# A change to a kernel

A Trainium2 kernel in raw Bass. Each change is traced through the code before it is run; then its result is given, and at the end why.

## The inputs

The reference program's inputs, by name, type and shape:

~~~text
x: float32 [128, 32, 256]
ctx_1024: float32 [128, 257, 256]
L0_xattn_Wq: float32 [256, 256]
L0_xattn_bq: float32 [256]
L0_xattn_Wk: float32 [256, 256]
L0_xattn_bk: float32 [256]
L0_xattn_Wv: float32 [256, 256]
L0_xattn_bv: float32 [256]
L0_xattn_Wo: float32 [256, 256]
L0_xattn_bo: float32 [256]
L0_attn_in_w: float32 [512, 256]
L0_attn_in_b: float32 [512]
L0_attn_conv_w: float32 [512, 1, 3]
L0_attn_conv_b: float32 [512]
L0_attn_x_proj_w: float32 [80, 512]
L0_attn_x_proj_b: float32 [80]
L0_attn_dt_w: float32 [512, 64]
L0_attn_dt_b: float32 [512]
L0_attn_A_log: float32 [512, 16]
L0_attn_D_param: float32 [512]
L0_attn_out_w: float32 [256, 512]
L0_attn_out_b: float32 [256]
L0_ffn_w_gate: float32 [1024, 256]
L0_ffn_w_up: float32 [1024, 256]
L0_ffn_w_down: float32 [256, 1024]
~~~

## The kernel

This version passes the check below. Parts that the changes do not touch are left out, as marked.

~~~python
import concourse.bass as bass
from concourse import mybir
from contextlib import ExitStack
SEQS, LEN, DIM, KEYS = 128, 32, 256, 257
INNER, STATES, RANK, HIDDEN = 512, 16, 64, 1024
P = 128
BLOCKS = 8
TOK = SEQS * LEN // BLOCKS
BSEQ = SEQS // BLOCKS
GROUPS = TOK // P
GSEQ = P // LEN
HALVES = DIM // P
TILES = INNER // P
KT = HIDDEN // P
CHUNK = 2
CPT = STATES // CHUNK
SLOTS = TILES * CPT
BG = 4
EPS = 1e-5
MAGIC = 12582912.0
SCALE = DIM ** -0.5
XROWS = RANK + STATES
PAIRED = (1, 4, 7)
A, B, C, D, E, F = range(6)
DT_BANK = (D, E, F, D)
CAP = 60.0
RING = 4
LEAD = {"scalar": 1, "gpsimd": 1, "vector": 0, "tensor": -1}
def _agenda():
    post = [(1, "y_last", 0), (2, "out_proj", 0), (3, "out_proj", 1), (3, "x2", 0), (4, "x2", 1), (4, "stats3", 0),
            (5, "norm3", 0), (7, "x_max", 0), (7, "scale_x", 0), (8, "round_x", 0), (8, "x_turn", 0),
            (9, "x_evac", 0)]
    for g in range(GROUPS):
        at = 10 + 4 * g
        post += [(at, "up", 2 * g), (at, "tanh", 2 * g), (at + 1, "gate", 2 * g),
                 (at + 1, "up", 2 * g + 1), (at + 1, "tanh", 2 * g + 1), (at + 2, "gate", 2 * g + 1),
                 (at + 2, "h_max", g), (at + 3, "scale_h", g), (at + 4, "round_h", g), (at + 4, "h_turn", g),
                 (at + 5, "h_evac", g), (at + 6, "down", g), (at + 7, "finish", g)]
    pre = [(1, "stats1", 0), (2, "norm1", 0), (4, "key_bias", 0), (4, "turn1", 0), (5, "evac1", 0),
           (5, "query", 0), (6, "q_evac", 0)]
    for g in range(GROUPS):
        at = 7 + 2 * g
        pre += [(at, "score", g), (at + 1, "s_max", g), (at + 1, "exp", g), (at + 1, "last_key", g),
                (at + 2, "p_turn", g), (at + 2, "p_sum", g), (at + 2, "p_evac", g), (at + 3, "attend", g),
                (at + 3, "z_evac", g), (at + 4, "z_turn", g), (at + 4, "zt_evac", g)]
    pre += [(18, "attn_out", 0), (18, "attn_out", 1), (18, "x1", 0), (19, "x1", 1), (19, "stats2", 0),
            (20, "norm2", 0), (22, "turn2", 0), (22, "evac2", 0)]
    for m, (a, b, c) in enumerate(((22, 23, 23), (23, 23, 24), (24, 24, 25), (24, 25, 25))):
        pre += [(a, "mix_in", m), (b, "h_evac_u", m), (c, "conv", m)]
    pre += [(24, "tanh_u", 0), (25, "silu", 0), (26, "tanh_u", 1), (26, "silu", 1), (27, "x_proj", 0),
            (27, "x_dbl", 0), (28, "dt", 0), (28, "cap", 0), (29, "softplus", 0), (29, "delta", 0),
            (29, "b_load", 0), (29, "b_load", 1), (30, "b_load", 2), (30, "dt", 1), (30, "cap", 1),
            (31, "softplus", 1), (31, "b_load", 3), (31, "delta", 1)]
    return {slot: [("post", p, g) for t, p, g in post if min(t, SLOTS - 1) == slot] +
                  [("pre", p, g) for t, p, g in sorted(pre, key=lambda e: e[0]) if t == slot]
            for slot in range(SLOTS)}
AGENDA = _agenda()
def perceiver_layer(nc, t, out):
    f32, bf16 = mybir.dt.float32, mybir.dt.bfloat16
    ALU, ACT, AX = mybir.AluOpType, mybir.ActivationFunctionType, mybir.AxisListType
    ctx = ExitStack()
    with ctx:
        def sb(name, shape, dt=f32):
            return ctx.enter_context(nc.sbuf_tensor(name, shape, dt))
        per_block = {}
        def sem(name, per):
            s = ctx.enter_context(nc.semaphore(name))
            per_block[id(s)] = (s, per)
            return s
        def reach(eng, s, block, count):
            value = block * per_block[id(s)][1] + count
            if not isinstance(value, int) or value > 0:
                eng.wait_ge(s, value)
        def after(eng, s, block, count):
            if count > 0:
                reach(eng, s, block, count)
        ident = sb("ident", [P, P])
        ident_b = sb("ident_b", [P, P], bf16)
        own_seq = sb("own_seq", [P, GSEQ])
# ... lines 80 to 101 left out
        pw = sb("pw", [P, GROUPS])
        x_in = [sb(f"x_in{i}", [P, GROUPS, DIM]) for i in range(2)]
        res = sb("res", [P, GROUPS, DIM])
        u = [sb(f"u{i}", [P, TILES, TOK]) for i in range(2)]
        delta = sb("delta", [P, TILES, TOK])
        w = sb("w", [P, TILES, TOK])
        brep = sb("brep", [P, STATES, TOK])
        y = sb("y", [P, TILES, TOK])
        decay = [sb(f"decay{i}", [P, CHUNK, BSEQ, LEN]) for i in range(2)]
        state = [sb(f"state{i}", [P, CHUNK, TOK]) for i in range(RING)]
        keys_t = [sb(f"keys_t{i}", [P, GSEQ, HALVES, KEYS]) for i in range(2)]
        keys_n = sb("keys_n", [P, GSEQ, 2, DIM])
        keys_l = sb("keys_l", [GSEQ, DIM])
        xn_t = sb("xn_t", [P, HALVES, TOK])
        q_t = sb("q_t", [P, HALVES, TOK])
        xn = sb("xn", [P, GROUPS, DIM])
        z_t = xn[:, :, :].rearrange("p g d -> p (g d)").rearrange("p (h t) -> p h t", h=HALVES)
        probs = [sb(f"probs{i}", [P, KEYS]) for i in range(2)]
        p_last = sb("p_last", [P, GSEQ])
        p_t = sb("p_t", [P, 2, P])
        pl_t = sb("pl_t", [GSEQ, P])
        z = sb("z", [P, DIM])
        h_pad = [sb(f"h_pad{i}", [P, BSEQ, LEN + 2]) for i in range(2)]
        tanh_u = q_t
        x_dbl = sb("x_dbl", [XROWS, TOK])
        junk = z
        xq_t = sb("xq_t", [P, HALVES, TOK], bf16)
        sg = sb("sg", [P, HIDDEN])
        hid = sb("hid", [P, HIDDEN])
        hq = sb("hq", [P, HIDDEN], bf16)
        xn3 = hid[:, :].rearrange("p (g d) -> p g d", g=GROUPS)
        xq = hq[:, :].rearrange("p (g d) -> p g d", g=GROUPS)
        hq_t = sb("hq_t", [P, KT, P], bf16)
        raw = [sb(f"raw{k}", [P, GROUPS, 6]) for k in range(3)]
        mv = [sb(f"mv{k}", [P, GROUPS, 2]) for k in range(3)]
        ve = [sb(f"ve{k}", [P, GROUPS]) for k in range(3)]
        rstd = [sb(f"rstd{k}", [P, GROUPS]) for k in range(3)]
# ... lines 139 to 149 left out
        hm = sb("hm", [P, GROUPS])
        ht = sb("ht", [P, GROUPS])
        hr = sb("hr", [P, GROUPS])
        sh = sb("sh", [P, GROUPS])
        beta = sb("beta", [P, GROUPS])
        wait_v = sb("wait_v", [P, 1])
        wait_p = sb("wait_p", [P, 1])
        hs = sb("hs", [P, GROUPS])
        hs127 = sb("hs127", [P, GROUPS])
        acc = ctx.enter_context(nc.psum_tensor("acc", [P, 2, TOK], f32))
        bank = ctx.enter_context(nc.psum_tensor("bank", [P, 6, TOK], f32))
        turned = bank[:, C, :].bitcast(bf16)
        stage = brep[:, :, :].rearrange("p n t -> p (n t)")
# ... lines 163 to 179 left out
        prep_p = sem("prep_p", 0)
# ... lines 181 to 191 left out
        rstd_ready = [sem(f"rstd_ready{k}", 1) for k in range(3)]
        xn_ready = [sem(f"xn_ready{k}", GROUPS) for k in range(3)]
# ... lines 194 to 204 left out
        probs_ready = sem("probs_ready", GROUPS)
        rsum_ready = sem("rsum_ready", GROUPS)
        p_last_ready = sem("p_last_ready", GROUPS)
        p_turned = sem("p_turned", GROUPS)
# ... lines 209 to 226 left out
        delta_ready = sem("delta_ready", TILES)
        w_done = sem("w_done", TILES)
        decay_ready = sem("decay_ready", SLOTS)
        input_ready = sem("input_ready", SLOTS)
        scan_done = sem("scan_done", SLOTS)
# ... lines 232 to 249 left out
        hid_ready = sem("hid_ready", 2 * GROUPS)
# ... lines 251 to 260 left out
        block = ctx.enter_context(nc.Block())
        def slots(engine, j, pre, scan, post):
            for slot in range(SLOTS):
                at = slot + LEAD[engine]
                if at < 0 and post:
                    yield "chunk", j - 2, at + SLOTS
                if 0 <= at < SLOTS and scan:
                    yield "chunk", j - 1, at
                if at >= SLOTS and pre:
                    yield "chunk", j, at - SLOTS
                for stage, part, g in AGENDA[slot]:
                    if stage == "post" and post:
                        yield part, j - 2, g
                    if stage == "pre" and pre:
                        yield part, j, g
        def phases(phase, eng):
            phase(0, 0, True, False, False)
            phase(1, 1, True, True, False)
            with eng.Fori(1, BLOCKS // 2) as i:
                phase(2 * i, 0, True, True, True)
                phase(2 * i + 1, 1, True, True, True)
            phase(BLOCKS, 0, False, True, True)
            phase(BLOCKS + 1, 1, False, False, True)
        @block.sync
        def _(sp):
            sp.dma_start(ident[:, :], t["ident"]).then_inc(w_loaded, 16)
            sp.dma_start(own_seq[:, :], t["own_seq"]).then_inc(w_loaded, 16)
            sp.dma_start(wq_s, t["Wq"]).then_inc(w_loaded, 16)
            sp.dma_start(wk_s, t["Wk"]).then_inc(w_loaded, 16)
            sp.dma_start(wv_s, t["Wv"]).then_inc(w_loaded, 16)
            sp.dma_start(o_w[:, :, :], t["WoT"]).then_inc(w_loaded, 16)
            for i, n in enumerate(("bq", "bk", "bv")):
                sp.dma_start(bias_s[:, i, :], t[n]).then_inc(w_loaded, 16)
            sp.dma_start(vo_row[:, :], t["bo"].partition_broadcast(P)).then_inc(w_loaded, 16)
            sp.dma_start(ob_row[:, :], t["out_b"].partition_broadcast(P)).then_inc(w_loaded, 16)
            sp.dma_start(in_w[:, :, :], t["in_wT"]).then_inc(w_loaded, 16)
            sp.dma_start(xp_w[:, :, :], t["x_proj_wT"]).then_inc(w_loaded, 16)
            sp.dma_start(dt_w[:, :], t["dt_wT"]).then_inc(w_loaded, 16)
            sp.dma_start(out_w[:, :, :], t["out_wT"]).then_inc(w_loaded, 16)
            sp.dma_start(cols[:, 0:7, :], t["cols"]).then_inc(w_loaded, 16)
            sp.dma_start(neg_a[:, :, :], t["A_log"]).then_inc(w_loaded, 16)
            sp.dma_start(xp_b[:, :], t["x_proj_b"]).then_inc(w_loaded, 16)
            sp.dma_start(ffn_f[0], t["w_gateT"]).then_inc(f_loaded, 16)
            sp.dma_start(ffn_f[1], t["w_upT"]).then_inc(f_loaded, 16)
            sp.dma_start(ffn_f[2], t["w_downT0"]).then_inc(f_loaded, 16)
            sp.dma_start(ffn_f[3], t["w_downT1"]).then_inc(f_loaded, 16)
            def phase(j, par, pre, scan, post):
                def load_keys_t(g):
                    reach(sp, scores_done, j, g - 1)
                    sp.dma_start(keys_t[g % 2][:, :, :, :], t["keys_t"][j * GROUPS + g])\
                        .then_inc(keys_t_loaded[g % 2], 16)
                def load_keys_n(g):
                    reach(sp, z_done, j, g)
                    sp.dma_start(keys_n[:, :, :, :], t["keys_n"][j * GROUPS + g]).then_inc(keys_n_loaded, 16)
                    sp.dma_start(keys_l[:, :], t["keys_l"][j * GROUPS + g]).then_inc(keys_n_loaded, 16)
                if pre:
                    reach(sp, x1_stored, j - 2, 16)
                    sp.dma_start(x_in[par][:, :, :], t["x"][j]).then_inc(x_loaded, 16)
                if pre:
                    load_keys_t(0)
                    load_keys_t(1)
                    load_keys_n(0)
                    load_keys_t(2)
                    load_keys_n(1)
                    load_keys_t(3)
                    load_keys_n(2)
                    load_keys_n(3)
                    reach(sp, res_biased[1], j, 1)
                    sp.dma_start(t["x1_scratch"][j], x_in[par][:, :, :]).then_inc(x1_stored, 16)
                    reach(sp, x_dbl_ready, j, 1)
                    reach(sp, b_loaded[BG - 1], j - 1, 16)
                    sp.dma_start(t["b_scratch"], x_dbl[RANK:XROWS, :]).then_inc(b_stored, 16)
                if post:
                    reach(sp, out_ready, j - 2, GROUPS)
                    sp.dma_start(out[j - 2], res[:, :, :]).then_inc(out_stored, 16)
                    reach(sp, out_stored, j - 2, 16)
                if scan:
                    reach(sp, x1_stored, j - 1, 16)
                    sp.dma_start(res[:, :, :], t["x1_scratch"][j - 1]).then_inc(res_loaded, 16)
            phases(phase, sp)
            sp.wait_ge(out_stored, 16 * BLOCKS)
            sp.wait_ge(x1_stored, 16 * BLOCKS)
            sp.wait_ge(b_stored, 16 * BLOCKS)
        @block.gpsimd
        def _(pool):
            nc.gpsimd.memset(ones, 1.0).then_inc(prep_p, 1)
            nc.gpsimd.memset(eps4[:, :], EPS).then_inc(prep_p, 1)
            nc.gpsimd.memset(magic[:, :], MAGIC).then_inc(prep_p, 1)
            nc.gpsimd.memset(pw[:, :], -0.5).then_inc(prep_p, 1)
            for i in range(2):
                nc.gpsimd.memset(h_pad[i][:, :, :], 0.0).then_inc(prep_p, 1)
                nc.gpsimd.memset(decay[i][:, :, :, :], 0.0).then_inc(prep_p, 1)
            pool.wait_ge(prep_p, 8)
            pool.wait_ge(w_ready, 1)
            def norm(k, block_, src, dst):
                reach(pool, moments_ready[k], block_, GROUPS)
                nc.gpsimd.tensor_tensor(ve[k][:, :], mv[k][:, :, 1], eps4[:, :], ALU.add).then_inc(var_ready[k], 1)
                reach(pool, var_ready[k], block_, 1)
                nc.gpsimd.tensor_tensor(rstd[k][:, :], ve[k][:, :], pw[:, :], ALU.pow).then_inc(rstd_ready[k], 1)
                reach(pool, rstd_ready[k], block_, 1)
                nc.gpsimd.tensor_tensor(wait_p[:, :], pw[:, 0:1], pw[:, 0:1], ALU.add)
                for g in range(GROUPS):
                    nc.gpsimd.tensor_scalar(dst[:, g, :], src[:, g, :], mv[k][:, g, 0:1], rstd[k][:, g:g + 1],
                                            ALU.subtract, ALU.mult).then_inc(xn_ready[k], 1)
            def add_row(k, block_, x, row):
                nc.gpsimd.tensor_tensor(x[:, :, :], x[:, :, :], row[:, :].unsqueeze(1).to_broadcast((P, GROUPS, DIM)),
                                        ALU.add).then_inc(res_biased[k], 1)
            def phase(j, par, pre, scan, post):
                for part, b, g in slots("gpsimd", j, pre, scan, post):
                    if part == "chunk":
                        m, c = divmod(g, CPT)
                        if c == 0:
                            reach(pool, w_done, b, m + 1)
                        if m == 0:
                            reach(pool, b_loaded[c * CHUNK * BG // STATES], b, 16)
                        reach(pool, summed, b, g - RING + 1)
                        nc.gpsimd.tensor_tensor(
                            state[g % RING][:, :, :],
                            w[:, m, :].unsqueeze(1).to_broadcast((P, CHUNK, TOK)),
                            brep[:, c * CHUNK:(c + 1) * CHUNK, :], ALU.mult).then_inc(input_ready, 1)
                    elif part == "norm3":
                        norm(2, b, res, xn3)
                    elif part == "norm1":
                        norm(0, b, x_in[par], xn)
                        reach(pool, xn_ready[0], b, GROUPS)
                        add_row(0, b, x_in[par], vo_row)
                    elif part == "norm2":
                        norm(1, b, x_in[par], xn)
                        reach(pool, xn_ready[1], b, GROUPS)
                        add_row(1, b, x_in[par], ob_row)
                    elif part == "last_key":
                        reach(pool, probs_ready, b, g + 1)
                        if g >= 1:
                            reach(pool, p_turned, b, g)
                        nc.gpsimd.tensor_tensor(p_last[:, :], own_seq[:, :],
                                                probs[g % 2][:, KEYS - 1:KEYS].to_broadcast((P, GSEQ)),
                                                ALU.mult).then_inc(p_last_ready, 1)
            phases(phase, pool)
        @block.scalar
        def _(act):
            act.wait_ge(w_loaded, 16 * 18)
            nc.scalar.activation(neg_a[:, :, :], neg_a[:, :, :], ACT.Exp).then_inc(prep_a, 1)
            act.wait_ge(prep_a, 1)
            nc.scalar.activation(neg_a[:, :, :], neg_a[:, :, :], ACT.Copy, scale=-1.0).then_inc(prep_a, 1)
            act.wait_ge(w_ready, 1)
            act.wait_ge(prep_p, 8)
            def phase(j, par, pre, scan, post):
                for part, b, g in slots("scalar", j, pre, scan, post):
                    if part == "chunk":
                        m, c = divmod(g, CPT)
                        if c == 0:
                            reach(act, delta_ready, b, m + 1)
                        reach(act, scan_done, b, g - 1)
                        d = delta[:, m, :].rearrange("p (q l) -> p q l", l=LEN)[:, :, 1:LEN]
                        for i in range(CHUNK):
                            n = c * CHUNK + i
                            last = nc.scalar.activation(decay[g % 2][:, i, :, 1:LEN], d, ACT.Exp,
                                                        scale=neg_a[:, m, n:n + 1])
                        last.then_inc(decay_ready, 1)
                    elif part == "scale_x":
                        reach(act, alphas_ready, b, 3)
                        for i in range(GROUPS):
                            nc.scalar.activation(xn3[:, i, :], xn3[:, i, :], ACT.Identity, bias=magic[:, 0:1],
                                                 scale=sx[:, i:i + 1]).then_inc(x_scaled, 1)
                    elif part == "x_evac":
                        reach(act, xq_turned, b, 1)
                        nc.scalar.activation(xq_t[:, :, :].rearrange("p h t -> p (h t)"), turned,
                                             ACT.Copy).then_inc(xq_t_ready, 1)
                    elif part == "tanh":
                        reach(act, gate_done, b, g + 1)
                        after(act, hid_ready, b, g - 1)
                        nc.scalar.activation(sg[:, g % 2 * TOK:(g % 2 + 1) * TOK], bank[:, A, :], ACT.Tanh,
                                             scale=ag[:, g // 2:g // 2 + 1]).then_inc(gate_tanh, 1)
                    elif part == "scale_h":
                        reach(act, hscale_ready, b, g + 1)
                        nc.scalar.activation(hid[:, :], hid[:, :], ACT.Identity, bias=magic[:, 0:1],
                                             scale=sh[:, g:g + 1]).then_inc(h_scaled, 1)
                    elif part == "h_evac":
# ... lines 439 to 453 left out
                    elif part == "exp":
# ... lines 455 to 458 left out
                        nc.scalar.activation(probs[g % 2][:, :], bank[:, D, 0:KEYS], ACT.Exp,
                                             bias=ebias[:, g:g + 1], scale=SCALE,
                                             accum_out=esum[:, g:g + 1]).then_inc(probs_ready, 1)
                    elif part == "p_evac":
                        reach(act, p_turned, b, g + 1)
# ... lines 464 to 507 left out
                    elif part == "softplus":
                        lo, hi = (0, 3) if g == 0 else (3, 4)
                        reach(act, capped, b, hi)
                        nc.scalar.activation(w[:, lo:hi, :], w[:, lo:hi, :], ACT.Exp).then_inc(exp_done, 1)
                        reach(act, exp_done, b, g + 1)
                        nc.scalar.activation(w[:, lo:hi, :], w[:, lo:hi, :], ACT.Ln, bias=1.0).then_inc(log_ready, 1)
            phases(phase, act)
        @block.vector
        def _(dve):
            link_count = [0]
            def link(ins):
                link_count[0] += 1
                ins.then_inc(prep_v, 1)
                dve.wait_ge(prep_v, link_count[0])
            dve.wait_ge(w_loaded, 16 * 18)
            dve.wait_ge(prep_p, 8)
            nc.vector.tensor_copy(ident_b[:, :], ident[:, :])
            for i in range(2):
                nc.vector.tensor_scalar(bk_rep[:, i, :], ones, bias_s[:, 1, i:i + 1], None, ALU.mult)
                nc.vector.tensor_scalar(bv_rep[:, i, :], ones, bias_s[:, 2, i:i + 1], None, ALU.mult)
            link(nc.vector.tensor_tensor(cols[:, TAP_B, :], cols[:, TAP1, :], cols[:, IN_B, :], ALU.mult))
            link(nc.vector.tensor_tensor(cols[:, TAP_B, :], cols[:, TAP_B, :], cols[:, CONV_B, :], ALU.add))
# ... lines 530 to 550 left out
            for i, q, n in parts:
                link(nc.vector.tensor_scalar(ffn_f[i], ffn_f[i], inv_s[:, n:n + 1], MAGIC, ALU.mult, ALU.add))
                link(nc.vector.tensor_scalar(ffn_f[i], ffn_f[i], MAGIC, 1.0, ALU.subtract, ALU.min))
                link(nc.vector.tensor_scalar(q, ffn_f[i], -1.0, None, ALU.max))
            nc.vector.tensor_scalar(ffn_s[:, :], ffn_s[:, :], 1.0 / 127.0, None, ALU.mult).then_inc(w_ready, 1)
            dve.wait_ge(w_ready, 1)
            dve.wait_ge(prep_a, 2)
            def phase(j, par, pre, scan, post):
                def stats(k, block_, x):
                    for i in range(GROUPS):
                        nc.vector.bn_stats(raw[k][:, i, :], x[:, i, :]).then_inc(stats_done[k], 1)
                    reach(dve, stats_done[k], block_, GROUPS)
                    nc.vector.memset(wait_v[:, :], 0.0)
                    for i in range(GROUPS):
                        nc.vector.bn_aggr(mv[k][:, i, :], raw[k][:, i, :]).then_inc(moments_ready[k], 1)
                for part, b, g in slots("vector", j, pre, scan, post):
                    if part == "chunk":
                        m, c = divmod(g, CPT)
                        reach(dve, decay_ready, b, g + 1)
                        reach(dve, input_ready, b, g + 1)
                        st = state[g % RING][:, :, :]
                        flat = st.rearrange("p c t -> p (c t)")
                        nc.vector.tensor_tensor_scan(flat, decay[g % 2][:, :, :, :].rearrange("p c q l -> p (c q l)"),
                                                     flat, 0.0, ALU.mult, ALU.add).then_inc(scan_done, 1)
                        if c in PAIRED:
                            reach(dve, scan_done, b, g + 1)
                            nc.vector.tensor_tensor(st[:, 0, :], st[:, 0, :], st[:, 1, :], ALU.add).then_inc(paired, 1)
                        if c == 1 and m:
                            done = m - 1
                            reach(dve, summed, b, (done + 1) * CPT)
                            reach(dve, mixed, b - 1, 2)
                            nc.vector.scalar_tensor_tensor(y[:, done, :], u[1 - par][:, done, :],
                                                           cols[:, D_SKIP, done:done + 1], acc[:, done % 2, :],
                                                           ALU.mult, ALU.add).then_inc(y_ready, 1)
                    elif part == "x2":
                        reach(dve, mixed, b, g + 1)
                        if g == 0:
                            reach(dve, res_loaded, b, 16)
                        r = res[:, 2 * g:2 * g + 2, :].rearrange("p g d -> p (g d)")
                        nc.vector.tensor_tensor(r, bank[:, A + g, :], r, ALU.add).then_inc(x2_ready, 1)
                    elif part == "stats3":
                        reach(dve, x2_ready, b, 2)
                        stats(2, b, res)
                    elif part == "x_max":
                        reach(dve, xn_ready[2], b, GROUPS)
                        nc.vector.tensor_reduce(amx[:, :], xn3[:, :, :], AX.X, ALU.max, apply_absolute_value=True)\
                            .then_inc(xmax_done, 1)
                        reach(dve, xmax_done, b, 1)
                        nc.vector.tensor_scalar(amx[:, :], amx[:, :], 1e-5, None, ALU.max).then_inc(xclip_done, 1)
                        reach(dve, xclip_done, b, 1)
# ... lines 601 to 605 left out
                        reach(dve, xinv_done, b, 1)
                        nc.vector.tensor_scalar(sx[:, :], iax[:, :], 127.0, None, ALU.mult).then_inc(alphas_ready, 1)
                        reach(dve, alphas_ready, b, 2)
                        nc.vector.tensor_tensor(hs[:, :], ag[:, :], au[:, :], ALU.mult).then_inc(alphas_ready, 1)
                        nc.vector.scalar_tensor_tensor(hs127[:, :], ag[:, :], 127.0, au[:, :], ALU.mult, ALU.mult)\
                            .then_inc(alphas_ready, 1)
                        reach(dve, alphas_ready, b, 5)
                    elif part == "round_x":
                        reach(dve, x_scaled, b, GROUPS)
                        nc.vector.tensor_scalar(xq[:, :, :], xn3[:, :, :], MAGIC, 127.0, ALU.subtract, ALU.min)\
                            .then_inc(xq_ready, 1)
                    elif part == "gate":
                        reach(dve, gate_tanh, b, g + 1)
                        half = slice(g % 2 * TOK, (g % 2 + 1) * TOK)
                        nc.vector.scalar_tensor_tensor(sg[:, half], sg[:, half], 1.0, bank[:, A, :],
                                                       ALU.add, ALU.mult).then_inc(gated, 1)
                        reach(dve, gated, b, g + 1)
                        reach(dve, up_done, b, g + 1)
                        after(dve, hq_ready, b, g // 2)
                        nc.vector.tensor_tensor(hid[:, half], sg[:, half], bank[:, B, :], ALU.mult)\
                            .then_inc(hid_ready, 1)
                    elif part == "h_max":
                        reach(dve, hid_ready, b, 2 * g + 2)
                        nc.vector.tensor_reduce(hm[:, g:g + 1], hid[:, :], AX.X, ALU.max, apply_absolute_value=True)\
                            .then_inc(hmax_done, 1)
                        reach(dve, hmax_done, b, g + 1)
                        nc.vector.tensor_scalar(ht[:, g:g + 1], hm[:, g:g + 1], hs[:, g:g + 1], 1e-5,
                                                ALU.mult, ALU.max).then_inc(hclip_done, 1)
                        reach(dve, hclip_done, b, g + 1)
                        nc.vector.reciprocal(hr[:, g:g + 1], ht[:, g:g + 1]).then_inc(hinv_done, 1)
# ... lines 636 to 638 left out
                        nc.vector.tensor_scalar(sh[:, g:g + 1], hr[:, g:g + 1], hs127[:, g:g + 1], None,
                                                ALU.mult).then_inc(hscale_ready, 1)
                    elif part == "round_h":
                        reach(dve, h_scaled, b, g + 1)
# ... lines 643 to 645 left out
                    elif part == "finish":
                        reach(dve, down_done, b, g + 1)
                        reach(dve, beta_ready, b, g + 1)
                        nc.vector.scalar_tensor_tensor(res[:, g, :], bank[:, C, 0:DIM], beta[:, g:g + 1],
                                                       res[:, g, :], ALU.mult, ALU.add).then_inc(out_ready, 1)
                    elif part == "y_last":
                        reach(dve, summed, b, SLOTS)
                        nc.vector.scalar_tensor_tensor(y[:, TILES - 1, :], u[par][:, TILES - 1, :],
                                                       cols[:, D_SKIP, TILES - 1:TILES], acc[:, 1, :],
                                                       ALU.mult, ALU.add).then_inc(y_ready, 1)
                    elif part == "stats1":
                        reach(dve, x_loaded, b, 16)
                        stats(0, b, x_in[par])
                    elif part == "stats2":
                        reach(dve, x1_ready, b, 2)
                        stats(1, b, x_in[par])
                    elif part == "key_bias":
                        reach(dve, xn_ready[0], b, GROUPS)
                        for i in range(GROUPS):
                            reach(dve, kb_part, b, i)
                            nc.vector.scalar_tensor_tensor(junk[:, :], xn[:, i, :], 1.0, kb_row[:, :],
                                                           ALU.mult, ALU.mult, accum_out=kb[:, i:i + 1])\
                                .then_inc(kb_part, 1)
# ... lines 669 to 672 left out
                    elif part == "s_max":
# ... lines 674 to 679 left out
                            .then_inc(nmax_done, 1)
                        reach(dve, nmax_done, b, g + 1)
                        nc.vector.scalar_tensor_tensor(ebias[:, one], kb[:, one], SCALE, nmx[:, one],
                                                       ALU.mult, ALU.add).then_inc(ebias_ready, 1)
                    elif part == "p_sum":
                        reach(dve, probs_ready, b, g + 1)
                        nc.vector.reciprocal(rsum[:, g:g + 1], esum[:, g:g + 1]).then_inc(rsum_ready, 1)
                    elif part == "x1":
                        reach(dve, attn_done, b, g + 1)
                        if g == 0:
                            reach(dve, res_biased[0], b, 1)
                        r = x_in[par][:, 2 * g:2 * g + 2, :].rearrange("p g d -> p (g d)")
                        nc.vector.tensor_tensor(r, bank[:, D + g, :], r, ALU.add).then_inc(x1_ready, 1)
                    elif part == "conv":
                        ug = u[par][:, g, :].rearrange("p (q l) -> p q l", l=LEN)
                        reach(dve, h_ready, b, g + 1)
                        for i, (tap, at) in enumerate(((TAP0, 0), (TAP2, 2))):
                            reach(dve, conv_done, b, 2 * g + i)
                            nc.vector.scalar_tensor_tensor(ug, h_pad[g % 2][:, :, at:at + LEN], cols[:, tap, g:g + 1],
                                                           ug, ALU.mult, ALU.add).then_inc(conv_done, 1)
                    elif part == "silu":
                        reach(dve, tanh_done, b, g + 1)
                        uh = u[par][:, 2 * g:2 * g + 2, :].rearrange("p m t -> p (m t)")
                        nc.vector.scalar_tensor_tensor(uh, tanh_u[:, :, :].rearrange("p m t -> p (m t)"), 1.0, uh,
                                                       ALU.add, ALU.mult).then_inc(u_ready, 1)
                    elif part == "cap":
                        lo, hi = (0, 3) if g == 0 else (3, 4)
                        for m in range(lo, hi):
                            reach(dve, dt_done, b, m + 1)
                            reach(dve, input_ready, b - 1, (m + 1) * CPT)
                            nc.vector.tensor_scalar(w[:, m, :], bank[:, DT_BANK[m], :], cols[:, DT_B, m:m + 1],
                                                    CAP, ALU.add, ALU.min).then_inc(capped, 1)
                    elif part == "delta":
                        lo, hi = (0, 3) if g == 0 else (3, 4)
                        reach(dve, log_ready, b, g + 1)
                        for m in range(lo, hi):
                            reach(dve, decay_ready, b - 1, (m + 1) * CPT)
                            nc.vector.scalar_tensor_tensor(delta[:, m, :], bank[:, DT_BANK[m], :],
                                                           cols[:, DT_B, m:m + 1], w[:, m, :],
                                                           ALU.add, ALU.max).then_inc(delta_ready, 1)
                        for m in range(lo, hi):
                            reach(dve, delta_ready, b, m + 1)
                            nc.vector.tensor_tensor(w[:, m, :], delta[:, m, :], u[par][:, m, :], ALU.mult)\
                                .then_inc(w_done, 1)
            phases(phase, dve)
        @block.tensor
        def _(pe):
            def mm(o, l, r, first=True, last=True):
                return nc.tensor.matmul(o, l, r, start=first, stop=last)
            pe.wait_ge(w_loaded, 16 * 18)
# ... lines 730 to 747 left out
            pe.wait_ge(w_ready, 1)
            def phase(j, par, pre, scan, post):
                for part, b, g in slots("tensor", j, pre, scan, post):
                    if part == "chunk":
# ... lines 752 to 830 left out
                    elif part == "p_turn":
# ... lines 832 to 834 left out
                        for k in range(2):
                            nc.tensor.transpose(bank[:, E, k * P:(k + 1) * P], probs[g % 2][:, k * P:(k + 1) * P],
                                                ident[:, :])
                        mm(bank[0:GSEQ, E, 2 * P:3 * P], p_last[:, :], ident[:, :]).then_inc(p_turned, 1)
                    elif part == "attend":
                        reach(pe, p_t_ready, b, g + 1)
# ... lines 841 to 893 left out
    def rows(m, parts):
        return m.reshape(parts, P, -1).transpose(1, 0, 2)
    def col(v):
        return v.reshape(TILES, P).T
    conv = a["L0_attn_conv_w"].reshape(INNER, 3)
    own = (np.arange(P)[:, None] // LEN == np.arange(GSEQ)[None, :]).astype(np.float32)
    down = rows(a["L0_ffn_w_down"].T, KT)
# ... lines 901 to 923 left out
def kernel(**inputs):
# ... lines 925 to 930 left out
    t = {k: nc.dram_tensor(f"in_{k}", v.shape, mybir.dt.from_np(v.dtype), kind="ExternalInput").ap()
         for k, v in laid.items()}
    t["x1_scratch"] = nc.dram_tensor("x1_scratch", (BLOCKS, P, GROUPS, DIM), f32).ap()
    t["b_scratch"] = nc.dram_tensor("b_scratch", (STATES, TOK), f32).ap()
    out = nc.dram_tensor("out", (BLOCKS, P, GROUPS, DIM), f32, kind="ExternalOutput").ap()
# ... lines 936 to 939 left out
~~~

## The check

Each version is built for the chip and then run in the instruction-level simulator with its race detector on. The run must end, and the outputs must be finite and agree with the reference within bounds. A version can fail by a data race, a semaphore race, a deadlock, NaN or inf, wrong values, a read of memory that it has not written, or a refusal by the build. The simulator fills memory that was never written with NaN and refuses most reads of bytes that still belong to an earlier tile.

## Change 1, to the kernel above

~~~diff
--- before.py
+++ after.py
@@ -20,40 +20,39 @@
 MAGIC = 12582912.0
 SCALE = DIM ** -0.5
 XROWS = RANK + STATES
-PAIRED = (1, 4, 7)
+PAIRED = (0, 2, 3, 5, 6)
 A, B, C, D, E, F = range(6)
 DT_BANK = (D, E, F, D)
 CAP = 60.0
 RING = 4
 LEAD = {"scalar": 1, "gpsimd": 1, "vector": 0, "tensor": -1}
+POST = [
+    ("y_last", [1]), ("out_proj", [2, 3]), ("x2", [3, 4]), ("stats3", [4]), ("rstd3", [5]), ("xn3", [5]),
+    ("x_max", [6]), ("scale_x", [7]), ("round_x", [8]), ("x_turn", [8]), ("x_evac", [9]),
+    ("up", [10, 12, 14, 16, 18, 20, 22, 24]), ("tanh", [11, 13, 15, 17, 19, 21, 23, 25]),
+    ("gate", [11, 13, 15, 17, 19, 21, 23, 25]), ("h_max", [13, 17, 21, 25]), ("scale_h", [14, 18, 22, 26]),
+    ("round_h", [15, 19, 23, 27]), ("h_turn", [16, 20, 24, 28]), ("h_evac", [17, 21, 25, 29]),
+    ("down", [18, 22, 26, 30]), ("finish", [19, 23, 27, 31]),
+]
+PRE = [
+    ("stats1", [1]), ("rstd1", [2]), ("xn1", [2]), ("key_bias", [3]), ("turn1", [3]), ("evac1", [4]),
+    ("query", [5]), ("q_evac", [6]), ("score", [7, 9, 11, 13]), ("s_max", [8, 10, 12, 14]),
+    ("exp", [8, 10, 12, 14]), ("p_sum", [9, 11, 13, 15]), ("p_turn", [9, 11, 13, 15]),
+    ("p_evac", [10, 12, 14, 16]), ("attend", [11, 13, 15, 17]), ("z_evac", [11, 13, 15, 17]),
+    ("z_turn", [12, 14, 16, 18]), ("zt_evac", [12, 14, 16, 18]), ("attn_out", [19, 19]), ("x1", [19, 19]),
+    ("stats2", [20]), ("rstd2", [21]), ("xn2", [21]), ("turn2", [22]), ("evac2", [22]),
+    ("mix_in", [23, 23, 24, 25]), ("h_evac_u", [23, 24, 25, 26]), ("conv", [24, 24, 25, 26]),
+    ("tanh_u", [25, 26]), ("silu", [25, 26]), ("x_proj", [27]), ("x_dbl", [27]), ("dt", [28, 30]),
+    ("cap", [28, 30]), ("softplus", [29, 31]), ("delta", [29, 31]), ("times_u", [29, 31]),
+    ("b_load", [29, 29, 30, 31]),
+]
 def _agenda():
-    post = [(1, "y_last", 0), (2, "out_proj", 0), (3, "out_proj", 1), (3, "x2", 0), (4, "x2", 1), (4, "stats3", 0),
-            (5, "norm3", 0), (7, "x_max", 0), (7, "scale_x", 0), (8, "round_x", 0), (8, "x_turn", 0),
-            (9, "x_evac", 0)]
-    for g in range(GROUPS):
-        at = 10 + 4 * g
-        post += [(at, "up", 2 * g), (at, "tanh", 2 * g), (at + 1, "gate", 2 * g),
-                 (at + 1, "up", 2 * g + 1), (at + 1, "tanh", 2 * g + 1), (at + 2, "gate", 2 * g + 1),
-                 (at + 2, "h_max", g), (at + 3, "scale_h", g), (at + 4, "round_h", g), (at + 4, "h_turn", g),
-                 (at + 5, "h_evac", g), (at + 6, "down", g), (at + 7, "finish", g)]
-    pre = [(1, "stats1", 0), (2, "norm1", 0), (4, "key_bias", 0), (4, "turn1", 0), (5, "evac1", 0),
-           (5, "query", 0), (6, "q_evac", 0)]
-    for g in range(GROUPS):
-        at = 7 + 2 * g
-        pre += [(at, "score", g), (at + 1, "s_max", g), (at + 1, "exp", g), (at + 1, "last_key", g),
-                (at + 2, "p_turn", g), (at + 2, "p_sum", g), (at + 2, "p_evac", g), (at + 3, "attend", g),
-                (at + 3, "z_evac", g), (at + 4, "z_turn", g), (at + 4, "zt_evac", g)]
-    pre += [(18, "attn_out", 0), (18, "attn_out", 1), (18, "x1", 0), (19, "x1", 1), (19, "stats2", 0),
-            (20, "norm2", 0), (22, "turn2", 0), (22, "evac2", 0)]
-    for m, (a, b, c) in enumerate(((22, 23, 23), (23, 23, 24), (24, 24, 25), (24, 25, 25))):
-        pre += [(a, "mix_in", m), (b, "h_evac_u", m), (c, "conv", m)]
-    pre += [(24, "tanh_u", 0), (25, "silu", 0), (26, "tanh_u", 1), (26, "silu", 1), (27, "x_proj", 0),
-            (27, "x_dbl", 0), (28, "dt", 0), (28, "cap", 0), (29, "softplus", 0), (29, "delta", 0),
-            (29, "b_load", 0), (29, "b_load", 1), (30, "b_load", 2), (30, "dt", 1), (30, "cap", 1),
-            (31, "softplus", 1), (31, "b_load", 3), (31, "delta", 1)]
-    return {slot: [("post", p, g) for t, p, g in post if min(t, SLOTS - 1) == slot] +
-                  [("pre", p, g) for t, p, g in sorted(pre, key=lambda e: e[0]) if t == slot]
-            for slot in range(SLOTS)}
+    found = {slot: [] for slot in range(SLOTS)}
+    for stage, parts in (("post", POST), ("pre", PRE)):
+        for slot in range(SLOTS):
+            for part, at in parts:
+                found[slot] += [(stage, part, g) for g, when in enumerate(at) if when == slot]
+    return found
 AGENDA = _agenda()
 def perceiver_layer(nc, t, out):
     f32, bf16 = mybir.dt.float32, mybir.dt.bfloat16
@@ -107,7 +106,7 @@
         w = sb("w", [P, TILES, TOK])
         brep = sb("brep", [P, STATES, TOK])
         y = sb("y", [P, TILES, TOK])
-        decay = [sb(f"decay{i}", [P, CHUNK, BSEQ, LEN]) for i in range(2)]
+        decay = [sb(f"decay{i}", [P, CHUNK, BSEQ, LEN]) for i in range(3)]
         state = [sb(f"state{i}", [P, CHUNK, TOK]) for i in range(RING)]
         keys_t = [sb(f"keys_t{i}", [P, GSEQ, HALVES, KEYS]) for i in range(2)]
         keys_n = sb("keys_n", [P, GSEQ, 2, DIM])
@@ -126,7 +125,7 @@
         x_dbl = sb("x_dbl", [XROWS, TOK])
         junk = z
         xq_t = sb("xq_t", [P, HALVES, TOK], bf16)
-        sg = sb("sg", [P, HIDDEN])
+        sg = sb("sg", [P, TOK])
         hid = sb("hid", [P, HIDDEN])
         hq = sb("hq", [P, HIDDEN], bf16)
         xn3 = hid[:, :].rearrange("p (g d) -> p g d", g=GROUPS)
@@ -153,7 +152,6 @@
         sh = sb("sh", [P, GROUPS])
         beta = sb("beta", [P, GROUPS])
         wait_v = sb("wait_v", [P, 1])
-        wait_p = sb("wait_p", [P, 1])
         hs = sb("hs", [P, GROUPS])
         hs127 = sb("hs127", [P, GROUPS])
         acc = ctx.enter_context(nc.psum_tensor("acc", [P, 2, TOK], f32))
@@ -349,19 +347,15 @@
             nc.gpsimd.memset(pw[:, :], -0.5).then_inc(prep_p, 1)
             for i in range(2):
                 nc.gpsimd.memset(h_pad[i][:, :, :], 0.0).then_inc(prep_p, 1)
+            for i in range(3):
                 nc.gpsimd.memset(decay[i][:, :, :, :], 0.0).then_inc(prep_p, 1)
-            pool.wait_ge(prep_p, 8)
+            pool.wait_ge(prep_p, 9)
             pool.wait_ge(w_ready, 1)
-            def norm(k, block_, src, dst):
+            def rsqrt(k, block_):
                 reach(pool, moments_ready[k], block_, GROUPS)
                 nc.gpsimd.tensor_tensor(ve[k][:, :], mv[k][:, :, 1], eps4[:, :], ALU.add).then_inc(var_ready[k], 1)
                 reach(pool, var_ready[k], block_, 1)
                 nc.gpsimd.tensor_tensor(rstd[k][:, :], ve[k][:, :], pw[:, :], ALU.pow).then_inc(rstd_ready[k], 1)
-                reach(pool, rstd_ready[k], block_, 1)
-                nc.gpsimd.tensor_tensor(wait_p[:, :], pw[:, 0:1], pw[:, 0:1], ALU.add)
-                for g in range(GROUPS):
-                    nc.gpsimd.tensor_scalar(dst[:, g, :], src[:, g, :], mv[k][:, g, 0:1], rstd[k][:, g:g + 1],
-                                            ALU.subtract, ALU.mult).then_inc(xn_ready[k], 1)
             def add_row(k, block_, x, row):
                 nc.gpsimd.tensor_tensor(x[:, :, :], x[:, :, :], row[:, :].unsqueeze(1).to_broadcast((P, GROUPS, DIM)),
                                         ALU.add).then_inc(res_biased[k], 1)
@@ -378,23 +372,23 @@
                             state[g % RING][:, :, :],
                             w[:, m, :].unsqueeze(1).to_broadcast((P, CHUNK, TOK)),
                             brep[:, c * CHUNK:(c + 1) * CHUNK, :], ALU.mult).then_inc(input_ready, 1)
-                    elif part == "norm3":
-                        norm(2, b, res, xn3)
-                    elif part == "norm1":
-                        norm(0, b, x_in[par], xn)
+                    elif part == "rstd3":
+                        rsqrt(2, b)
+                    elif part == "rstd1":
+                        rsqrt(0, b)
+                    elif part == "rstd2":
+                        rsqrt(1, b)
+                    elif part == "evac1":
                         reach(pool, xn_ready[0], b, GROUPS)
                         add_row(0, b, x_in[par], vo_row)
-                    elif part == "norm2":
-                        norm(1, b, x_in[par], xn)
+                    elif part == "evac2":
                         reach(pool, xn_ready[1], b, GROUPS)
                         add_row(1, b, x_in[par], ob_row)
-                    elif part == "last_key":
-                        reach(pool, probs_ready, b, g + 1)
-                        if g >= 1:
-                            reach(pool, p_turned, b, g)
-                        nc.gpsimd.tensor_tensor(p_last[:, :], own_seq[:, :],
-                                                probs[g % 2][:, KEYS - 1:KEYS].to_broadcast((P, GSEQ)),
-                                                ALU.mult).then_inc(p_last_ready, 1)
+                    elif part == "times_u":
+                        for m in ((0, 1, 2) if g == 0 else (3,)):
+                            reach(pool, delta_ready, b, m + 1)
+                            nc.gpsimd.tensor_tensor(w[:, m, :], delta[:, m, :], u[par][:, m, :], ALU.mult)\
+                                .then_inc(w_done, 1)
             phases(phase, pool)
         @block.scalar
         def _(act):
@@ -403,18 +397,18 @@
             act.wait_ge(prep_a, 1)
             nc.scalar.activation(neg_a[:, :, :], neg_a[:, :, :], ACT.Copy, scale=-1.0).then_inc(prep_a, 1)
             act.wait_ge(w_ready, 1)
-            act.wait_ge(prep_p, 8)
+            act.wait_ge(prep_p, 9)
             def phase(j, par, pre, scan, post):
                 for part, b, g in slots("scalar", j, pre, scan, post):
                     if part == "chunk":
                         m, c = divmod(g, CPT)
                         if c == 0:
                             reach(act, delta_ready, b, m + 1)
-                        reach(act, scan_done, b, g - 1)
+                        reach(act, scan_done, b, g - 2 if g >= 2 else g - 1)
                         d = delta[:, m, :].rearrange("p (q l) -> p q l", l=LEN)[:, :, 1:LEN]
                         for i in range(CHUNK):
                             n = c * CHUNK + i
-                            last = nc.scalar.activation(decay[g % 2][:, i, :, 1:LEN], d, ACT.Exp,
+                            last = nc.scalar.activation(decay[g % 3][:, i, :, 1:LEN], d, ACT.Exp,
                                                         scale=neg_a[:, m, n:n + 1])
                         last.then_inc(decay_ready, 1)
                     elif part == "scale_x":
@@ -428,8 +422,8 @@
                                              ACT.Copy).then_inc(xq_t_ready, 1)
                     elif part == "tanh":
                         reach(act, gate_done, b, g + 1)
-                        after(act, hid_ready, b, g - 1)
-                        nc.scalar.activation(sg[:, g % 2 * TOK:(g % 2 + 1) * TOK], bank[:, A, :], ACT.Tanh,
+                        after(act, hid_ready, b, g)
+                        nc.scalar.activation(sg[:, :], bank[:, A, :], ACT.Tanh,
                                              scale=ag[:, g // 2:g // 2 + 1]).then_inc(gate_tanh, 1)
                     elif part == "scale_h":
                         reach(act, hscale_ready, b, g + 1)
@@ -520,7 +514,7 @@
                 ins.then_inc(prep_v, 1)
                 dve.wait_ge(prep_v, link_count[0])
             dve.wait_ge(w_loaded, 16 * 18)
-            dve.wait_ge(prep_p, 8)
+            dve.wait_ge(prep_p, 9)
             nc.vector.tensor_copy(ident_b[:, :], ident[:, :])
             for i in range(2):
                 nc.vector.tensor_scalar(bk_rep[:, i, :], ones, bias_s[:, 1, i:i + 1], None, ALU.mult)
@@ -563,6 +557,11 @@
                     nc.vector.memset(wait_v[:, :], 0.0)
                     for i in range(GROUPS):
                         nc.vector.bn_aggr(mv[k][:, i, :], raw[k][:, i, :]).then_inc(moments_ready[k], 1)
+                def normed(k, block_, x, to):
+                    reach(dve, rstd_ready[k], block_, 1)
+                    for i in range(GROUPS):
+                        nc.vector.tensor_scalar(to[:, i, :], x[:, i, :], mv[k][:, i, 0:1], rstd[k][:, i:i + 1],
+                                                ALU.subtract, ALU.mult).then_inc(xn_ready[k], 1)
                 for part, b, g in slots("vector", j, pre, scan, post):
                     if part == "chunk":
                         m, c = divmod(g, CPT)
@@ -570,7 +569,7 @@
                         reach(dve, input_ready, b, g + 1)
                         st = state[g % RING][:, :, :]
                         flat = st.rearrange("p c t -> p (c t)")
-                        nc.vector.tensor_tensor_scan(flat, decay[g % 2][:, :, :, :].rearrange("p c q l -> p (c q l)"),
+                        nc.vector.tensor_tensor_scan(flat, decay[g % 3][:, :, :, :].rearrange("p c q l -> p (c q l)"),
                                                      flat, 0.0, ALU.mult, ALU.add).then_inc(scan_done, 1)
                         if c in PAIRED:
                             reach(dve, scan_done, b, g + 1)
@@ -591,6 +590,8 @@
                     elif part == "stats3":
                         reach(dve, x2_ready, b, 2)
                         stats(2, b, res)
+                    elif part == "xn3":
+                        normed(2, b, res, xn3)
                     elif part == "x_max":
                         reach(dve, xn_ready[2], b, GROUPS)
                         nc.vector.tensor_reduce(amx[:, :], xn3[:, :, :], AX.X, ALU.max, apply_absolute_value=True)\
@@ -617,12 +618,12 @@
                     elif part == "gate":
                         reach(dve, gate_tanh, b, g + 1)
                         half = slice(g % 2 * TOK, (g % 2 + 1) * TOK)
-                        nc.vector.scalar_tensor_tensor(sg[:, half], sg[:, half], 1.0, bank[:, A, :],
+                        nc.vector.scalar_tensor_tensor(sg[:, :], sg[:, :], 1.0, bank[:, A, :],
                                                        ALU.add, ALU.mult).then_inc(gated, 1)
                         reach(dve, gated, b, g + 1)
                         reach(dve, up_done, b, g + 1)
                         after(dve, hq_ready, b, g // 2)
-                        nc.vector.tensor_tensor(hid[:, half], sg[:, half], bank[:, B, :], ALU.mult)\
+                        nc.vector.tensor_tensor(hid[:, half], sg[:, :], bank[:, B, :], ALU.mult)\
                             .then_inc(hid_ready, 1)
                     elif part == "h_max":
                         reach(dve, hid_ready, b, 2 * g + 2)
@@ -659,6 +660,10 @@
                     elif part == "stats2":
                         reach(dve, x1_ready, b, 2)
                         stats(1, b, x_in[par])
+                    elif part == "xn1":
+                        normed(0, b, x_in[par], xn)
+                    elif part == "xn2":
+                        normed(1, b, x_in[par], xn)
                     elif part == "key_bias":
                         reach(dve, xn_ready[0], b, GROUPS)
                         for i in range(GROUPS):
@@ -683,6 +688,11 @@
                                                        ALU.mult, ALU.add).then_inc(ebias_ready, 1)
                     elif part == "p_sum":
                         reach(dve, probs_ready, b, g + 1)
+                        if g >= 1:
+                            reach(dve, p_turned, b, g)
+                        nc.vector.tensor_tensor(p_last[:, :], own_seq[:, :],
+                                                probs[g % 2][:, KEYS - 1:KEYS].to_broadcast((P, GSEQ)),
+                                                ALU.mult).then_inc(p_last_ready, 1)
                         nc.vector.reciprocal(rsum[:, g:g + 1], esum[:, g:g + 1]).then_inc(rsum_ready, 1)
                     elif part == "x1":
                         reach(dve, attn_done, b, g + 1)
@@ -717,10 +727,6 @@
                             nc.vector.scalar_tensor_tensor(delta[:, m, :], bank[:, DT_BANK[m], :],
                                                            cols[:, DT_B, m:m + 1], w[:, m, :],
                                                            ALU.add, ALU.max).then_inc(delta_ready, 1)
-                        for m in range(lo, hi):
-                            reach(dve, delta_ready, b, m + 1)
-                            nc.vector.tensor_tensor(w[:, m, :], delta[:, m, :], u[par][:, m, :], ALU.mult)\
-                                .then_inc(w_done, 1)
             phases(phase, dve)
         @block.tensor
         def _(pe):
~~~

### Trace

1. The diff, in order.
- `PAIRED` goes from (1, 4, 7) to (0, 2, 3, 5, 6).
- `_agenda` is rebuilt from the tables `POST` and `PRE`. Within a slot, the parts now follow table order.
- `decay` goes from 2 to 3 buffers, indexed by `g % 3`. `sg` shrinks to `[P, TOK]`. `wait_p` goes.
- `prep_p` is awaited at 9 instead of 8.
- Pool `norm` splits into `rsqrt` on Pool and `normed` on Vector. `add_row` moves to parts `evac1` and `evac2`.
- `p_last` moves from Pool to Vector `p_sum`.
- The multiply by `u` moves from Vector `delta` to Pool `times_u`.
- The Scalar chunk waits on `scan_done` with count `g - 2 if g >= 2 else g - 1`. `tanh` waits on `hid_ready` with count `g`.

2. `prep_p`: ones, eps4, magic and pw give 4, `h_pad` gives 2 and `decay` gives 3, so 9 in all. The Pool, Scalar and Vector waits all say 9, and the zero at position 0 of each `decay` buffer is written before use. This agrees.

3. Can `decay[g % 3]` be overwritten early? At g = 3 the previous user is chunk 0, and the wait is count 1, so scan 0 is done. At g = 31 the buffer is 1, last used by g = 28, and the wait is count 29. Across blocks, g = 0 uses buffer 0, last used by chunk 30 of the previous block, and the wait is `32b - 1` = 31 scans of that block. g = 1 uses buffer 1, last used by chunk 31, and the wait is `32b`. g = 2 uses buffer 2, last used by chunk 29, and also waits `32b`. The conditional count covers the wrap, since 32 is not a multiple of 3.

4. `PAIRED`: after a scan, `reach(dve, scan_done, b, g + 1)` precedes the add in place. The Pool refill of the ring waits on `summed`. The tensor side and the declaration of `paired` are left out, so their counts cannot be checked.

5. `normed` on Vector reads `mv` and `rstd` after `reach(dve, rstd_ready[k], block_, 1)`. Pool reached `moments_ready` at `GROUPS` before it produced `rstd`, so Vector's own `bn_aggr` results are complete too. `x` was awaited through `x_loaded`, `x1_ready` or `x2_ready`. The add onto `x_in` follows `reach(pool, xn_ready[0], b, GROUPS)`, and likewise for 1. The reads therefore precede the overwrite.

6. `times_u` on Pool uses SBUF operands only, which suits the engine: the Trainium skill (GPSIMD Engine Reference) says it cannot access PSUM. Is `w[:, m, :]` still being read by `delta`? `reach(pool, delta_ready, b, m + 1)` closes that. Can the next block rewrite `delta[:, m]` while Pool reads it? `cap` first reaches `input_ready, b - 1, (m + 1) * CPT`, and those Pool chunks follow `w_done` at m + 1. That closes it. Pool chunk 0 of the new block is met in slot 31, after `times_u 0` in slot 29, so Pool does not wait on its own later work.

7. `p_sum` writes `p_last` after `probs_ready` at g + 1 and `p_turned` at g. It stands before `p_turn` in both the table and the slot. For g = 1 the slot is 11, and `p_turned` at 1 comes from slot 9. No cycle is visible there.

8. `sg` now holds one half. `tanh` g waits for `hid_ready` at g. At g = 1 (slot 13) that needs gate 0 (slot 11), which is earlier. At g = 7 (slot 25) it needs gate 6 (slot 23). This is consistent.

9. The new order must also respect every wait that Vector makes on Vector's own output. `gate` has `after(dve, hq_ready, b, g // 2)` before it writes `hid[:, half]`. That protects the rounding of the previous group, which reads all of `hid`. For g = 0 and 1 the count is 0, so there is no wait. For g = 2 the count is 1, so it needs `round_h` 0. Where do the two stand?
- Before: for group 1, `at = 14`, so gate 2 was in slot 15, while `round_h` 0 was at `10 + 4` = slot 14. The round was issued first.
- After: `("gate", [11, 13, 15, ...])` puts gate 2 in slot 15. `("round_h", [15, 19, 23, 27])` puts `round_h` 0 in slot 15 as well.

10. Within slot 15 the builder runs `for part, at in parts` over `POST`, where the order is `tanh`, `gate`, `h_max`, `scale_h`, `round_h`. Vector's stream therefore holds chunk 15, then gate 2, then `round_h` 0. Gate 2 issues a wait for `hq_ready >= b * per + 1`. The same clash recurs for gate 4 with `round_h` 1 in slot 19, and for gate 6 with `round_h` 2 in slot 23.

11. Could something else raise `hq_ready`? The increment in `round_h` (lines 643 to 645) and the declaration are left out. The role is fixed by the count `g // 2`: one per group, protecting the `hid` that `round_h` consumes. `round_h` is a Vector branch that starts with `reach(dve, h_scaled, b, g + 1)`. The other printed rounding, `round_x`, raises `xq_ready` instead. So the increment belongs to an instruction queued behind the wait.

12. Does some overlap save it? The waiting instruction sits in Vector's own in-order stream, and the Trainium skill (TensorE page) gives strict FIFO for Vector, with reordering only on TensorE. `round_h` 0 cannot pass gate 2. Scalar can finish `scale_h` 0 from slot 14, but that does not help, because the consumer is never reached.

13. First occurrence: post work starts at `phase(2 * i, ...)` with i = 1, so b = 0. No earlier block has raised `hq_ready`, so it stands at 0 against a wait for 1. Vector stops for good. Scalar then stalls on `scan_done` and Pool on `summed`.

14. Remaining places: `conv` 0 and 1 in slot 24 follow `h_evac_u` 0 (slot 23) and 1 (slot 24, earlier in the table). `dt`, `cap`, `softplus` and `delta` keep their order. SBUF grows by 4 KiB for `decay` and shrinks by 2 KiB for `sg`, which is a small change. No race is visible in phases 0 and 1.

15. Weighing: the moved arithmetic and the third `decay` buffer are covered by their waits. The self-wait of gate 2 on `round_h` 0 holds on every schedule and comes in the first block with post work. The expected result is a deadlock. The remaining doubt lies in the left-out increment lines of `hq_ready`.

Verdict before the run: it deadlocks (chance of passing: 4 in 100).

### Result

The version deadlocked.

~~~text
DeadlockException: Deadlock detected!
simulate(): machine quiescent with 8 timeline(s) still parked — deadlock:
  Core 0: DVE waits for an instruction of its own.
  The program has branches, so an instruction said to be still to come may never run.
  Core 0: DVE is stuck at I-3013 (TensorTensor, kernel.py:626): hq_ready (Sem199) is 0 and must be >= 1. DVE I-3015 (TensorScalarPtr, kernel.py:645) would add 1, but comes 1 instruction after this wait, on the same engine; 15 more instructions would add to it.
  Core 0: PL is stuck at I-622 (TensorTensor, kernel.py:371): summed (Sem176) is 47 and must be >= 48. PE I-4824 (Matmult, kernel.py:734) adds 1 on each pass of its loop, and PE is stuck in that loop at I-5091; 96 more instructions would add to it.
  Core 0: ACT is stuck at I-1470 (EventSemaphore, just before kernel.py:468): z_done (Sem153) is 10 and must be >= 11. PE I-5014 (Matmult, kernel.py:734) adds 1 on each pass of its loop, and PE is stuck in that loop at I-5091; 7 more instructions would add to it.
  Core 0: PE is stuck at I-5091 (EventSemaphore, just before kernel.py:842): p_last_ready (Sem150) is 11 and must be >= 12. DVE I-2913 (TensorTensor, kernel.py:693) adds 1 on each pass of its loop, and DVE is stuck in that loop at I-3013; 7 more instructions would add to it.
  Core 0: SP is stuck at I-6352 (FusedRegOps, just before kernel.py:312): z_done (Sem153) is 10 and must be >= 11. PE I-5014 (Matmult, kernel.py:734) adds 1 on ea
~~~

## Trying a fix

Steps 9 and 10 found it: DVE I-3013 at line 626 is gate 2, stuck with hq_ready at 0 against 1; its producer, I-3015 at line 645, is round_h 0, queued behind it. Listing round_h before gate in POST also mends slots 19 and 23.

~~~diff
--- before.py
+++ after.py
@@ -31,6 +31,7 @@
     ("x_max", [6]), ("scale_x", [7]), ("round_x", [8]), ("x_turn", [8]), ("x_evac", [9]),
     ("up", [10, 12, 14, 16, 18, 20, 22, 24]), ("tanh", [11, 13, 15, 17, 19, 21, 23, 25]),
+    ("round_h", [15, 19, 23, 27]),
     ("gate", [11, 13, 15, 17, 19, 21, 23, 25]), ("h_max", [13, 17, 21, 25]), ("scale_h", [14, 18, 22, 26]),
-    ("round_h", [15, 19, 23, 27]), ("h_turn", [16, 20, 24, 28]), ("h_evac", [17, 21, 25, 29]),
+    ("h_turn", [16, 20, 24, 28]), ("h_evac", [17, 21, 25, 29]),
     ("down", [18, 22, 26, 30]), ("finish", [19, 23, 27, 31]),
 ]
~~~

In slots 15, 19 and 23 Vector now issues round_h before the gate that waits for it. Its input comes from scale_h one slot earlier, after h_max, so no cycle is visible. No count or allocation changes. The remaining risk is a second fault in post work after slot 15, which the stop hid, or in the left-out tensor lines that share the banks and ring. That risk is moderate. Chance of passing: 82 in 100.

The patched version passed the check.

The run confirms that the cycle is gone and that nothing it hid fails the check; the patched version was not run on a chip. The reorder cures the fault and keeps `after(dve, hq_ready, b, g // 2)`. Slots 14, 18, 22 and 26, where the first agenda had `round_h`, would be another place for it; that was not run with the new tables.

## Why change 1 failed

The rule comes from the code and the message: a queue cannot pass its own wait. The original agenda protected these lines by putting `round_h` 0 in slot 14, one slot before gate 2. The Trainium skill's TensorE page gives strict FIFO for VectorE, so a chip would hang too (not run).

The trace in hindsight. The forecast was right, by the right cause. Steps 9 and 10 decided it.

Step 13 is false in "Scalar then stalls on `scan_done`": the message has ACT waiting on `z_done`, 10 against 11. Its claim about Pool and `summed` is right.

Step 11 rested on the left-out increment of `hq_ready`, and the message settles that doubt. Step 4 left the `summed` and `paired` counts open. The patched version passed with the same `PAIRED`, which supports those counts in the simulator only.

To carry over. When a schedule is rebuilt so that parts in one slot follow table order, check each wait that an engine makes on a count which only its own instructions raise: the increments that the wait counts must come earlier in that engine's queue, in an earlier slot or earlier within the same slot.
